# A change to a kernel

A Trainium2 kernel in raw Bass. Each change is traced through the code before it is run; then its result is given, and at the end why.

## The inputs

From the reference program:

~~~python
kernel_name = 'mk_sandwich_d1_jaxref_r4_687e42'
~~~

The reference program's inputs, by name, type and shape:

~~~text
L0_attn_x: float32 [8, 512, 256]
L0_attn_W_in: float32 [1088, 256]
L0_attn_dw_weight: float32 [512, 4]
L0_attn_dw_bias: float32 [512]
L0_attn_W_bc: float32 [4096, 512]
L0_attn_W_out: float32 [256, 512]
L0_attn_skip: float32 [512]
L0_attn_A_log: float32 [32, 32]
L0_attn_dt_bias: float32 [32]
L0_ffn_W1: float32 [1024, 256]
L0_ffn_b1: float32 [1024]
L0_ffn_W2: float32 [256, 1024]
L0_ffn_b2: float32 [256]
~~~

## The kernel

This version passes the check below. Parts that the changes do not touch are left out, as marked.

~~~python
from contextlib import ExitStack
import concourse.bass as bass
from concourse import mybir
F32 = mybir.dt.float32
ALU = mybir.AluOpType
ACT = mybir.ActivationFunctionType
AX = mybir.AxisListType
P = 128
B, T, D = 8, 512, 256
TT = T // P
KD = D // P
DI = 512
KI = DI // P
H, N, DH = 32, 32, 16
HP = P // N
HG = H // HP
NJ = 4
# ... lines 18 to 24 stand in the diff
EXP_CAP = 2e4
TINY = 1e-12
class Signal:
    def __init__(self, ctx, nc, name, per, step=1, credited=True):
        self.sem, self.per, self.step = ctx.enter_context(nc.semaphore(name)), per, step
        self.given = per if credited else 0
    def at(self, b, item):
        return (b * self.per + self.given + item + 1) * self.step
class Own:
    def __init__(self, sem):
        self.sem, self.n = sem, 0
    def one(self):
        self.n += 1
        return 1
# ... lines 39 to 42 left out
def project(nc, a, dram):
    with ExitStack() as ctx:
        def sb(name, shape):
            return ctx.enter_context(nc.sbuf_tensor(name, shape, F32))
        def sem(name):
            return ctx.enter_context(nc.semaphore(name))
        ident = sb("p_ident", [P, P])
# ... lines 50 to 62 left out
        conv = sb("conv", [P, KI, T])
        val = sb("val", [P, KI, T])
        gate = sb("gate", [P, KI, T])
# ... lines 66 to 76 stand in the diff
        ps_w = [ctx.enter_context(nc.psum_tensor(f"ps_w{k}", [P, T], F32)) for k in range(BANKS)]
        ps_l = ctx.enter_context(nc.psum_tensor("ps_l", [P, T], F32))
# ... lines 79 to 84 stand in the diff
        xn_ready = sig("xn_ready", TT)
        var_ready = sig("var_ready", 1)
        sd_ready = sig("sd_ready", 1)
# ... lines 88 to 109 left out
        with nc.Block() as block:
            @block.sync
            def _(sp):
                for dst, src in ((ident, a["ident"]), (taps, a["taps"]), (dw_bias, a["dw_bias"]),
                                 (skip, a["skip"]), (dt_bias, a["dt_bias"])):
                    sp.dma_start(dst.ap(), src).then_inc(consts_in, 16)
                sp.dma_start(w_in.ap(), a["w_inT"].rearrange("(k p) o -> p k o", p=P)).then_inc(consts_in, 16)
                for s in (compact_in, steps_stored, val_stored, gate_stored, svg_stored, u_stored):
                    sp.sem_inc(s.sem, s.given * s.step)
                with sp.Fori(0, B) as b:
                    sp.wait_ge(logit_ready.sem, logit_ready.at(b, 0))
                    for n in range(2):
                        sp.dma_start(compact[:, n, :], logits[n * H:(n + 1) * H, :].rearrange("h (c t) -> h c t", c=TT)
                                     ).then_inc(compact_in.sem, compact_in.step)
                    sp.wait_ge(gate_ready.sem, gate_ready.at(b, KI - 1))
                    sp.dma_start(dram["gateT"][b], gate.ap()).then_inc(gate_stored.sem, gate_stored.step)
                    sp.wait_ge(val_ready.sem, val_ready.at(b, KI - 1))
                    sp.dma_start(dram["valT"][b], val.ap()).then_inc(val_stored.sem, val_stored.step)
                    sp.wait_ge(steps_ready.sem, steps_ready.at(b, 0))
                    for name, src in (("n_alpha", n_alpha.ap()), ("beta", beta.ap()), ("dt", dt.ap()),
# ... lines 130 to 136 stand in the diff
                    sp.wait_ge(u_ready.sem, u_ready.at(b, TT - 1))
                    sp.dma_start(dram["u"][b], u.ap()).then_inc(u_stored.sem, u_stored.step)
                for s in (steps_stored, val_stored, gate_stored, svg_stored, u_stored):
                    sp.wait_ge(s.sem, s.at(B - 1, s.per - 1))
            @block.gpsimd
            def _(pool):
                with pool.Fori(0, B) as b:
# ... lines 144 to 146 left out
            def _(pe):
                for s in (xT_made, logit_made, tile_made, u_made):
                    pe.sem_inc(s.sem, s.given * s.step)
                pe.wait_ge(consts_in, 96)
                def transpose_xn(b):
                    pe.wait_ge(xn_ready.sem, xn_ready.at(b, TT - 1))
                    pe.wait_ge(xnT_ready.sem, xnT_ready.at(b, -1))
                    for k in range(KD):
                        for t in range(TT):
                            mm = pe.transpose(ps_x[k][:, t * P:(t + 1) * P], xn[:, t, k * P:(k + 1) * P], ident.ap())
                    mm.then_inc(xT_made.sem, xT_made.step)
                def tile(b, i):
# ... lines 159 to 164 left out
                    col = (DI + i * P) if i < KI else (i - KI) * P
                    for k in range(KD):
                        mm = pe.matmul(ps_w[i % BANKS].ap(), w_in[:, k, col:col + P], xnT[:, k, :],
                                       start=(k == 0), stop=(k == KD - 1))
                    mm.then_inc(tile_made.sem, tile_made.step)
                def body(b, last):
                    pe.wait_ge(xnT_ready.sem, xnT_ready.at(b, KD - 1))
                    pe.wait_ge(logit_ready.sem, logit_ready.at(b, -1))
                    for k in range(KD):
                        mm = pe.matmul(ps_l[0:2 * H, :], w_in[:, k, 2 * DI:2 * DI + 2 * H], xnT[:, k, :],
# ... lines 175 to 181 left out
                    for t in range(TT):
                        pe.wait_ge(val_ready.sem, val_ready.at(b, KI - 1))
                        pe.wait_ge(u_ready.sem, u_ready.at(b, t - 2))
                        for k in range(KI):
                            mm = pe.transpose(ps_u[t % 2][:, k * P:(k + 1) * P], val[:, k, t * P:(t + 1) * P], ident.ap())
# ... lines 187 to 239 left out
            def _(dve):
# ... lines 241 to 285 left out
                def step_sizes(b):
                    dve.wait_ge(one_ez_ready.sem, one_ez_ready.at(b, 0))
                    dve.wait_ge(steps_stored.sem, steps_stored.at(b, -1))
                    dve.tensor_scalar(kd.ap(), w.ap(), 1.0, TINY, ALU.subtract, ALU.max).then_inc(own.sem, own.one())
                    dve.wait_ge(own.sem, own.n)
                    dve.reciprocal(dt.ap(), kd.ap()).then_inc(own.sem, own.one())
                    dve.wait_ge(own.sem, own.n)
                    dve.tensor_tensor(dt.ap(), dt.ap(), ez.ap(), ALU.mult).then_inc(own.sem, own.one())
                    dve.wait_ge(exps_ready.sem, exps_ready.at(b, 2))
                    dve.tensor_scalar(kd.ap(), ek.ap(), 1.0, 1.0 / K_MAX, ALU.add, ALU.mult).then_inc(own.sem, own.one())
                    dve.wait_ge(own.sem, own.n)
                    dve.tensor_tensor(dt.ap(), dt.ap(), lz.ap(), ALU.mult).then_inc(own.sem, own.one())
                    dve.reciprocal(kd.ap(), kd.ap()).then_inc(own.sem, own.one())
                    dve.wait_ge(own.sem, own.n)
                    dve.tensor_scalar(dt.ap(), dt.ap(), DT_MIN, DT_MAX, ALU.max, ALU.min).then_inc(own.sem, own.one())
                    dve.wait_ge(own.sem, own.n)
                    dve.tensor_tensor(kd.ap(), kd.ap(), dt.ap(), ALU.mult).then_inc(own.sem, own.one())
# ... lines 303 to 312 stand in the diff
                    dve.wait_ge(own.sem, own.n)
                    dve.tensor_tensor(gd.ap(), n_alpha.ap(), beta.ap(), ALU.mult).then_inc(steps_ready.sem, steps_ready.step)
                def body(b, last):
                    if not last:
                        layernorm(b + 1)
# ... lines 318 to 324 left out
                    for i in range(KI):
                        dve.wait_ge(val_ready.sem, val_ready.at(b, i))
                        dve.scalar_tensor_tensor(out=svg[:, i, :], in0=val[:, i, :], scalar=skip[:, i:i + 1],
                                                 in1=gate[:, i, :], op0=ALU.mult, op1=ALU.mult).then_inc(svg_ready.sem, svg_ready.step)
# ... lines 329 to 335 left out
                over_rows(dve, body)
def mix(nc, a, dram):
# ... lines 338 to 346 stand in the diff
        def ps(name):
            return ctx.enter_context(nc.psum_tensor("m_ps_" + name, [P, T], F32))
        def sem(name):
            return ctx.enter_context(nc.semaphore("m_" + name))
        def sig(name, per, step=1, credited=True):
            return Signal(ctx, nc, "m_" + name, per, step, credited)
# ... lines 353 to 367 stand in the diff
        raw = [sb(f"raw{s}", [P, NJ, T]) for s in range(2)]
        sq = sb("sq", [P, 2, T])
        scale = sb("scale", [P, NJ, T])
        rows_ = sb("rows", [P, T])
        compact = sb("compact", [P, SEG])
        factor = sb("factor", [P, SEG])
        k = [sb(f"k{s}", [P, 2, T]) for s in range(2)]
# ... lines 375 to 395 stand in the diff
        val_in = sig("val_in", 1, 16)
        u_in = [sig(f"u_in{s}", HG // 2, 16) for s in range(2)]
# ... lines 398 to 407 left out
        a_made = sig("a_made", HG * NJ)
        raw_ready = sig("raw_ready", HG * NJ)
        sq_ready = sig("sq_ready", HG * NJ)
        sums_made = sig("sums_made", HG * NJ)
# ... lines 412 to 415 left out
        scale_in = sig("scale_in", HG * HP, 16)
        scaled = sig("scaled", HG)
# ... lines 418 to 449 stand in the diff
                def heads(name, b, h, groups):
                    return dram[name][b].rearrange("(g h) t -> h g t", h=HP)[h, groups]
                def load_u(b, group):
                    heads_of_group = slice(group * HP * DH, (group + 1) * HP * DH)
                    sp.dma_start(u[:, group % 2], dram["u"][b][:, :, heads_of_group]
                                 ).then_inc(u_in[group % 2].sem, u_in[group % 2].step)
                def load_n_alpha(b, half):
                    groups = slice(half * HALF, (half + 1) * HALF)
                    for h in range(HP):
                        sp.dma_start(shear[h * N:(h + 1) * N, 1, groups, :],
                                     spread(heads("n_alpha", b, h, groups))).then_inc(n_alpha_in[half].sem, n_alpha_in[half].step)
                def load_beta(b, group):
                    for h in range(HP):
                        sp.dma_start(shear[h * N:(h + 1) * N, 0, group, :],
                                                           spread(dram["beta"][b, group * HP + h])).then_inc(beta_in[group].sem, beta_in[group].step)
                def load_e_end(b):
                    for h in range(HP):
                        sp.dma_start(e_end[h * N:(h + 1) * N, 0, :, :], spread(heads("e_end", b, h, slice(0, HG)))).then_inc(e_end_in.sem, e_end_in.step)
# ... lines 468 to 471 left out
                                     spread(dram["gd"][b, group * HP + h])).then_inc(d.sem, d.step)
# ... lines 473 to 508 left out
                def body(b, last):
                    for group in range(HG):
# ... lines 511 to 515 left out
                        if not last:
# ... lines 517 to 519 left out
                            if group == LAST - 1:
                                sp.wait_ge(a_made.sem, a_made.at(b, HG * NJ - 1))
                                sp.dma_start(valT.ap(), dram["valT"][b + 1]).then_inc(val_in.sem, val_in.step)
                            load_beta(b + 1, group)
                        if not (last and group >= LAST - 1):
                            sp.wait_ge(coef_ready.sem, coef_ready.at(b, group))
                            load_gd(*((b, group + 2) if group < LAST - 1 else (b + 1, group + 2 - HG)))
                        if ahead:
                            sp.wait_ge(y_made.sem, y_made.at(b, group - 1))
# ... lines 529 to 531 left out
                    if not last:
                        load_e_end(b + 1)
                over_rows(sp, body)
            @block.tensor
            def _(pe):
                for s in (a_made, sums_made, g_made, kT_made, dX_made, y_made):
                    pe.sem_inc(s.sem, s.given * s.step)
                pe.wait_ge(consts_in, 80)
                pe.wait_ge(const_set, 5)
                def products(b, group, js):
                    for j in js:
# ... lines 543 to 546 left out
                        for kt in range(KI):
                            mm = pe.matmul(ps_a[j % 2].ap(), w_bc[:, j, kt, :], valT[:, kt, :],
                                           start=(kt == 0), stop=(kt == KI - 1))
                        mm.then_inc(a_made.sem, a_made.step)
                        if j:
                            sum_squares(b, group, j - 1)
                def sum_squares(b, group, j):
                    pe.wait_ge(sq_ready.sem, sq_ready.at(b, group * NJ + j))
# ... lines 555 to 607 stand in the diff
                                heads = slice(h * N, (h + 1) * N)
# ... lines 609 to 615 stand in the diff
                inner(0, 0, True)
                def body(b, last):
                    for group in range(HG):
                        more = not (last and group >= LAST - 1)
# ... lines 620 to 624 left out
                        if not (last and group == LAST):
# ... lines 626 to 628 left out
            def _(act):
# ... lines 630 to 643 left out
                def evacuate(b, group, j, loads=True):
# ... lines 645 to 647 left out
                    act.wait_ge(a_made.sem, a_made.at(b, group * NJ + j))
                    act.wait_ge(sums_made.sem, sums_made.at(b, group * NJ + j - 2))
                    act.activation(sq[:, j % 2, :], ps_a[j % 2].ap(), ACT.Square).then_inc(sq_ready.sem, sq_ready.step)
                    act.activation(raw[s][:, j, :], ps_a[j % 2].ap(), ACT.Copy).then_inc(raw_ready.sem, raw_ready.step)
# ... lines 652 to 654 left out
                def norms(b, group):
                    act.wait_ge(sums_made.sem, sums_made.at(b, group * NJ + NJ - 1))
                    act.wait_ge(compact_in.sem, compact_in.at(b, group * NJ - 1))
                    act.activation(rows_.ap(), ps_s.ap(), ACT.Sqrt).then_inc(norm_ready.sem, norm_ready.step)
                def copy_kT(b, group):
# ... lines 660 to 666 stand in the diff
                    act.activation(y.ap(), ps_y.ap(), ACT.Copy).then_inc(y_ready.sem, y_ready.step)
                    act.wait_ge(y_ready.sem, y_ready.at(b, group))
                    for h in range(HP):
                        act.dma_start(dram["yT"][b, group, h * DH:(h + 1) * DH, :],
                                      y[h * N:h * N + DH, :]).then_inc(y_stored.sem, y_stored.step)
# ... lines 672 to 721 left out
            def _(dve):
                for s in (stepped, sum_ready, rows_ready, scaled, raw_used, k_ready, q_ready, g_ready, dX_ready,
                          coef_ready, X_ready):
                    dve.sem_inc(s.sem, s.given * s.step)
                dve.memset(one.ap(), 1.0).then_inc(const_set, 1)
                dve.memset(e_end.ap(), 1.0).then_inc(const_set, 1)
                dve.memset(factor.ap(), 1.0).then_inc(const_set, 1)
                dve.memset(ps_y.ap(), 0.0).then_inc(const_set, 1)
                dve.memset(carry.ap(), 1.0).then_inc(const_set, 1)
                own = Own(own_dve)
                dve.wait_ge(const_set, 5)
                dve.memset(carry[:, :, 0:1], 0.0).then_inc(own.sem, own.one())
                for row in range(2):
                    for comp in range(2):
                        dve.memset(psi[:, row, comp, :, :, 0:1], 1.0 if row == comp else 0.0).then_inc(own.sem, own.one())
                dve.wait_ge(own.sem, own.n)
# ... lines 738 to 746 stand in the diff
                    dve.wait_ge(beta_scaled.sem, beta_scaled.at(b, half * HALF + HALF - 1))
                    dve.wait_ge(stepped.sem, stepped.at(b, half - 1))
                    dve.wait_ge(raw_used.sem, raw_used.at(b - 1, half * HALF + HALF - 1))
                    dve.wait_ge(coef_ready.sem, coef_ready.at(b - 1, half * HALF + HALF - 1))
                def step_psi(b, half, first, last):
                    for i in range(first, last):
                        t = i // 2
                        if i:
# ... lines 755 to 761 stand in the diff
                                                    prod[:, :, ::-1, :], ALU.add)
                            ins.then_inc(steps.sem, steps.one()) if t < C - 1 else ins.then_inc(stepped.sem, stepped.step)
                def step_rows(b, half, t):
                    before = steps.n
                    for row in range(2):
                        if t:
                            dve.wait_ge(steps.sem, before if row else before - 1)
                        dve.tensor_tensor(prod[:, row], psi_t[half][:, row, :, :, t], shear_t[half][:, :, :, t],
                                          ALU.mult).then_inc(steps.sem, steps.one())
                    for row in range(2):
                        dve.wait_ge(steps.sem, before + 1 + row)
                        ins = dve.tensor_tensor(psi_t[half][:, row, :, :, t + 1], psi_t[half][:, row, :, :, t],
                                                prod[:, row, ::-1, :], ALU.add)
                        ins.then_inc(steps.sem, steps.one()) if row == 0 or t < C - 1 else ins.then_inc(stepped.sem, stepped.step)
# ... lines 776 to 786 left out
                def scales(b, group, between):
                    dve.wait_ge(compact_in.sem, compact_in.at(b, (group + 1) * NJ - 1))
                    dve.tensor_scalar(compact.ap(), compact.ap(), NORM_EPS, None, ALU.add).then_inc(own.sem, own.one())
                    between(1)
                    dve.wait_ge(own.sem, own.n)
                    dve.reciprocal(compact.ap(), compact.ap()).then_inc(own.sem, own.one())
                    between(1)
                    dve.wait_ge(factor_in.sem, factor_in.at(b, 3 * (group + 1) - 1))
                    dve.wait_ge(own.sem, own.n)
                    dve.tensor_tensor(compact.ap(), compact.ap(), factor.ap(), ALU.mult).then_inc(rows_ready.sem, rows_ready.step)
                    between(1)
                start_psi(0, 0)
                for t in range(C):
                    if t == C // 2:
                        scales(0, 0, lambda n: None)
                    step_rows(0, 0, t)
                log_sum(0, 0)
                clear_counts()
                def body(b, last):
                    dve.wait_ge(e_end_in.sem, e_end_in.at(b, HP - 1))
                    for group in range(HG):
# ... lines 808 to 814 stand in the diff
                            nonlocal done
                            n = min(n, end_at - done)
                            if n and done == 0:
# ... lines 818 to 834 stand in the diff
                        b_scaled = own.n
                        advance(1)
                        dve.wait_ge(raw_ready.sem, raw_ready.at(b, group * NJ + 3))
                        dve.tensor_tensor(r4[:, 2:4, :], r4[:, 2:4, :], scale[:, 2:4, :], ALU.mult).then_inc(scaled.sem, scaled.step)
# ... lines 839 to 845 stand in the diff
                        kz_made = own.n
                        advance(1)
                        dve.tensor_tensor(by_chunk(kt), over_rows_of(r4[:, 1, :]),
                                          psi[:, :, 1, group, :, 1:], ALU.mult).then_inc(own.sem, own.one())
                        kx_made = own.n
                        advance(1)
                        dve.wait_ge(scaled.sem, scaled.at(b, group))
                        dve.wait_ge(det_ready.sem, det_ready.at(b, group))
                        dve.tensor_tensor(r4[:, 2:4, :], r4[:, 2:4, :],
                                          det[s].ap().unsqueeze(1).to_broadcast([P, 2, T]), ALU.mult).then_inc(own.sem, own.one())
                        c_scaled = own.n
                        advance(1)
                        dve.wait_ge(own.sem, kx_made)
                        dve.tensor_tensor(k[s].ap(), k[s].ap(), kt.ap(), ALU.add).then_inc(k_ready.sem, k_ready.step)
                        advance(1)
                        dve.wait_ge(own.sem, c_scaled)
                        dve.wait_ge(k_ready.sem, k_ready.at(b, group))
                        dve.tensor_tensor(by_chunk(kt), over_rows_of(r4[:, 2, :]),
                                          psi[:, :, 1, group, :, 1:], ALU.mult).then_inc(own.sem, own.one())
                        advance(1)
                        dve.tensor_tensor(by_chunk(q[s])[:, ::-1], over_rows_of(r4[:, 3, :]),
                                          psi[:, :, 0, group, :, 1:], ALU.mult).then_inc(raw_used.sem, raw_used.step)
                        cz_made = own.n
                        advance(1)
                        dve.wait_ge(own.sem, cz_made)
                        dve.wait_ge(raw_used.sem, raw_used.at(b, group))
                        dve.tensor_tensor(q[s][:, 0, :], kt[:, 1, :], q[s][:, 0, :], ALU.subtract).then_inc(own.sem, own.one())
                        advance(1)
# ... lines 874 to 910 stand in the diff
                                advance(1)
                                dve.wait_ge(own.sem, v_made)
                            into = V.ap() if c else dX[:, 0]
                            dve.tensor_tensor(cross.ap(), coef[:, :, :, c].unsqueeze(3).to_broadcast([P, 2, 2, DH]),
                                              into.unsqueeze(1).to_broadcast([P, 2, 2, DH]), ALU.mult).then_inc(own.sem, own.one())
                            cross_made = own.n
                            advance(1)
                            dve.wait_ge(own.sem, cross_made)
# ... lines 919 to 928 stand in the diff
    F32R = mybir.dt.float32r
    with ExitStack() as ctx:
        def sb(name, shape, dt=F32):
            return ctx.enter_context(nc.sbuf_tensor("f_" + name, shape, dt))
        def sem(name):
            return ctx.enter_context(nc.semaphore("f_" + name))
        def sig(name, per, step=1, credited=True):
            return Signal(ctx, nc, "f_" + name, per, step, credited)
        ident = sb("ident", [P, P])
# ... lines 938 to 949 left out
        half = sb("half", [P, 2])
# ... lines 951 to 970 left out
        ps_o = [ctx.enter_context(nc.psum_tensor(f"f_ps_o{k}", [P, 2, D], F32)) for k in range(2)]
        ps_x = [ctx.enter_context(nc.psum_tensor(f"f_ps_x{k}", [P, T], F32)) for k in range(KD)]
        ps_h = [ctx.enter_context(nc.psum_tensor(f"f_ps_h{k}", [P, T], F32)) for k in range(2)]
        ps_2 = [ctx.enter_context(nc.psum_tensor(f"f_ps_2{k}", [P, 2, D], F32)) for k in range(2)]
        consts_in = sem("consts_in")
        weights_in = sem("weights_in")
        const_set = sem("const_set")
        sums_made = sem("sums_made")
# ... lines 979 to 995 left out
        g_ready = sig("g_ready", KF)
# ... lines 997 to 1011 left out
        with nc.Block() as block:
# ... lines 1013 to 1057 left out
            def _(pe):
# ... lines 1059 to 1061 left out
                def project_out(b, s, t):
# ... lines 1063 to 1065 left out
                    for k in range(KI):
                        mm = pe.matmul(ps_o[t // 2][:, t % 2, :], y[s][:, k, t * P:(t + 1) * P], w_out[:, k, :],
# ... lines 1068 to 1070 left out
                def transpose_xn(b):
                    pe.wait_ge(xn_ready.sem, xn_ready.at(b, 0))
                    pe.wait_ge(xl_ready.sem, xl_ready.at(b, -1))
                    for k in range(KD):
                        for t in range(TT):
                            mm = pe.transpose(ps_x[k][:, t * P:(t + 1) * P], xn[:, t, k * P:(k + 1) * P], ident.ap())
# ... lines 1077 to 1086 left out
                def body(b, s, i, left):
                    pe.wait_ge(xl_ready.sem, xl_ready.at(b, KD - 1))
                    for f in range(KF):
                        pe.wait_ge(g_ready.sem, g_ready.at(b, f - 2))
                        for k in range(KD):
                            for part in (xh, xl):
                                mm = pe.matmul(ps_h[f % 2].ap(), t1[:, k, f * P:(f + 1) * P], part[:, k, :],
# ... lines 1094 to 1102 left out
                    for t in range(TT):
                        for f in range(KF):
                            for part in (gh, gl):
                                mm = pe.matmul(ps_2[t // 2][:, t % 2, :], part[:, f, t * P:(t + 1) * P], t2[:, f, :],
                                               start=(f == 0 and part is gh), stop=(f == KF - 1 and part is gl),
                                               skip_group_check=True)
# ... lines 1109 to 1162 left out
            def _(dve):
# ... lines 1164 to 1232 left out
                def body(b, s, i, left):
# ... lines 1234 to 1254 left out
                    dve.reciprocal(rstd[2].ap(), sd[2].ap()).then_inc(own.sem, own.one())
# ... lines 1256 to 1259 left out
                    dve.tensor_tensor(res.ap(), x1[s].ap(), o2.ap(), ALU.add).then_inc(res_ready.sem, res_ready.step)
# ... lines 1261 to 1263 left out
                rows(dve, body)
def build(nc, a, out):
    def scratch(name, *shape):
# ... lines 1267 to 1273 stand in the diff
    }
    project(nc, a, dram)
    mix(nc, a, dram)
    ffn(nc, a, dram, out)
_OUTS = [((B, T, D), "float32")]
def kernel(L0_attn_x, L0_attn_W_in, L0_attn_dw_weight, L0_attn_dw_bias, L0_attn_W_bc, L0_attn_W_out, L0_attn_skip,
# ... lines 1280 to 1287 left out
    steps = w_in[2 * DI:].reshape(H, 2, D)
# ... lines 1289 to 1313 left out
~~~

## The check

Each version is built for the chip and then run in the instruction-level simulator with its race detector on. The run must end, and the outputs must be finite and agree with the reference within bounds. A version can fail by a data race, a semaphore race, a deadlock, NaN or inf, wrong values, a read of memory that it has not written, or a refusal by the build. The simulator fills memory that was never written with NaN and refuses most reads of bytes that still belong to an earlier tile.

## Change 1, to the kernel above

~~~diff
--- before.py
+++ after.py
@@ -18,7 +18,9 @@
 TAPS = 4
 FF = 1024
 KF = FF // P
-C = P
+C = 64
+NC = T // C
+PAIRS = NC // 2
 LN_EPS = 1e-5
 NORM_EPS = 1e-8
 DT_MIN, DT_MAX, K_MAX = 1e-4, 0.1, 0.5
@@ -66,11 +68,11 @@
         svg = sb("svg", [P, KI, T])
         u = sb("p_u", [P, TT, DI])
         logits = sb("logits", [2 * H, T])
-        compact = sb("p_compact", [P, 2, C])
+        compact = sb("p_compact", [P, 2, P])
         ez, ek, lz, w, dt, kd, zero, e_inv, n_alpha, beta = (
-            sb(name, [P, C]) for name in ("ez", "ek", "lz", "w", "dt", "kd", "zero", "e_inv", "n_alpha", "beta"))
-        gd = sb("gd", [P, C])
-        E = sb("E", [P, C + 1])
+            sb(name, [P, P]) for name in ("ez", "ek", "lz", "w", "dt", "kd", "zero", "e_inv", "n_alpha", "beta"))
+        gd = sb("gd", [P, P])
+        E = sb("E", [P, 2, C + 1])
         eps = sb("p_eps", [P, 1])
         ps_x = [ctx.enter_context(nc.psum_tensor(f"ps_x{k}", [P, T], F32)) for k in range(KD)]
         BANKS = 3
@@ -79,6 +81,8 @@
         ps_u = [ctx.enter_context(nc.psum_tensor(f"ps_u{k}", [P, T], F32)) for k in range(2)]
         def sig(name, per, step=1, credited=True):
             return Signal(ctx, nc, "p_" + name, per, step, credited)
+        def halves(v):
+            return v.ap().rearrange("p (c t) -> p c t", c=2)
         consts_in = sem("p_consts_in")
         const_set = sem("p_const_set")
         x_in = sig("x_in", 1, 16, credited=False)
@@ -130,7 +134,7 @@
                                       ("e_inv", e_inv.ap()), ("gd", gd.ap())):
                         sp.dma_start(dram[name][b].rearrange("h (c t) -> (h c) t", c=TT), src
                                      ).then_inc(steps_stored.sem, steps_stored.step)
-                    sp.dma_start(dram["e_end"][b].rearrange("h (c o) -> (h c) o", o=1), e_inv[:, C - 1:C]
+                    sp.dma_start(dram["e_end"][b].rearrange("h (c o) -> (h c) o", o=2), halves(e_inv)[:, :, C - 1]
                                  ).then_inc(steps_stored.sem, steps_stored.step)
                     sp.wait_ge(svg_ready.sem, svg_ready.at(b, KI - 1))
                     sp.dma_start(dram["svgT"][b], svg.ap()).then_inc(svg_stored.sem, svg_stored.step)
@@ -303,10 +307,12 @@
                     dve.wait_ge(own.sem, own.n)
                     dve.tensor_scalar(kd.ap(), kd.ap(), 1.0, None, ALU.add).then_inc(own.sem, own.one())
                     dve.wait_ge(own.sem, own.n)
-                    dve.tensor_tensor_scan(E[:, 1:], kd.ap(), zero.ap(), 1.0, ALU.mult, ALU.add).then_inc(own.sem, own.one())
-                    dve.wait_ge(own.sem, own.n)
-                    dve.reciprocal(e_inv.ap(), E[:, 1:]).then_inc(own.sem, own.one())
-                    dve.tensor_tensor(beta.ap(), dt.ap(), E[:, 0:C], ALU.mult).then_inc(own.sem, own.one())
+                    for c in range(2):
+                        dve.tensor_tensor_scan(E[:, c, 1:], halves(kd)[:, c, :], halves(zero)[:, c, :], 1.0,
+                                               ALU.mult, ALU.add).then_inc(own.sem, own.one())
+                    dve.wait_ge(own.sem, own.n)
+                    dve.reciprocal(halves(e_inv), E[:, :, 1:]).then_inc(own.sem, own.one())
+                    dve.tensor_tensor(halves(beta), halves(dt), E[:, :, 0:C], ALU.mult).then_inc(own.sem, own.one())
                     dve.wait_ge(own.sem, own.n)
                     dve.scalar_tensor_tensor(out=n_alpha.ap(), in0=dt.ap(), scalar=-1.0, in1=e_inv.ap(),
                                              op0=ALU.mult, op1=ALU.mult).then_inc(own.sem, own.one())
@@ -338,9 +344,7 @@
     LAST = HG - 1
     HALF = HG // 2
     SEG = NJ * HP * T // P
-    STEPS = (33, 33, 33, 29)
-    MID_STEPS, LATE_STEPS = 18, 6
-    assert sum(STEPS) == C
+    STEPS = C // HALF
     with ExitStack() as ctx:
         def sb(name, shape):
             return ctx.enter_context(nc.sbuf_tensor("m_" + name, shape, F32))
@@ -353,15 +357,14 @@
         ident = sb("ident", [P, P])
         head_sum = sb("head_sum", [P, N])
         causal = sb("causal", [P, C])
-        head_block = sb("head_block", [P, HP, DH])
-        carry = sb("carry", [P, TT, C])
+        carry = sb("carry", [P, NC, C])
         A = sb("A", [P, HG])
         nA = sb("nA", [P, HG])
         one = sb("one", [P, 1])
-        psi = sb("psi", [P, 2, 2, HG, TT, C + 1])
+        psi = sb("psi", [P, 2, 2, HG, NC, C + 1])
         shear = sb("shear", [P, 2, HG, T])
-        prod = sb("prod", [P, 2, 2, HALF * TT])
-        e_end = sb("e_end", [P, 2, HG, TT])
+        prod = sb("prod", [P, 2, 2, HALF * NC])
+        e_end = sb("e_end", [P, 2, HG, NC])
         w_bc = sb("w_bc", [P, NJ, KI, P])
         valT = sb("valT", [P, KI, T])
         u = sb("u", [P, 2, TT, HP * DH])
@@ -375,21 +378,20 @@
         q = [sb(f"q{s}", [P, 2, T]) for s in range(2)]
         det = [sb(f"det{s}", [P, T]) for s in range(2)]
         kt = sb("kt", [P, 2, T])
-        g = sb("g", [P, HP, T])
-        kT = sb("kT", [P, 2, (TT - 1) * P])
-        dX = sb("dX", [P, TT - 1, 2, DH])
-        X = sb("X", [P, TT - 1, 2, DH])
+        g = sb("g", [P, HP, PAIRS * C])
+        kT = sb("kT", [P, 2, T])
+        dX = sb("dX", [P, NC - 1, 2, DH])
+        X = sb("X", [P, NC - 1, 2, DH])
         cross = sb("cross", [P, 2, 2, DH])
         V = sb("V", [P, 2, DH])
-        end = sb("end", [P, 2, TT])
-        coef = sb("coef", [P, 2, 2, TT])
+        end = sb("end", [P, 2, NC])
+        coef = sb("coef", [P, 2, 2, NC])
         y = sb("y", [P, T])
         ps_a = [ps(f"a{n}") for n in range(2)]
         ps_s = ps("s")
-        ps_g = [ps(f"g{n}") for n in range(HP)]
+        ps_g = ctx.enter_context(nc.psum_tensor("m_ps_g", [P, HP, T], F32))
         ps_y = ps("y")
-        KW = (TT - 1) * P
-        ps_dX = ps_y[:, 0:(TT - 1) * 2 * DH]
+        ps_dX = ps_y[:, 0:(NC - 1) * 2 * DH]
         consts_in = sem("consts_in")
         const_set = sem("const_set")
         w_in = [sig(f"w_in{j}", HG, 16) for j in range(NJ)]
@@ -418,32 +420,34 @@
         raw_used = sig("raw_used", HG)
         k_ready = sig("k_ready", HG)
         q_ready = sig("q_ready", HG)
-        g_made = sig("g_made", HG * HP)
-        g_ready = sig("g_ready", HG * HP)
+        g_made = sig("g_made", HG)
+        g_ready = sig("g_ready", HG * 2)
         kT_made = sig("kT_made", HG * 2)
         kT_ready = sig("kT_ready", HG * 2)
         dX_made = sig("dX_made", HG)
         dX_ready = sig("dX_ready", HG)
         coef_ready = sig("coef_ready", HG)
-        X_ready = sig("X_ready", HG * (TT - 1))
+        X_ready = sig("X_ready", HG * (NC - 1))
         y_made = sig("y_made", HG)
         y_ready = sig("y_ready", HG)
         y_stored = sig("y_stored", HG * HP, 16)
         steps_dve, own_dve = sem("steps_dve"), sem("own_dve")
         def chunks(v):
-            return v.rearrange("p (c t) -> p c t", c=TT)
+            return v.rearrange("p (c t) -> p c t", c=NC)
         def by_chunk(v):
-            return v.ap().rearrange("p r (c t) -> p r c t", c=TT)
+            return v.ap().rearrange("p r (c t) -> p r c t", c=NC)
         def over_rows_of(v):
-            return chunks(v).unsqueeze(1).to_broadcast([P, 2, TT, C])
+            return chunks(v).unsqueeze(1).to_broadcast([P, 2, NC, C])
         def spread(src, parts=N):
             return src.unsqueeze(0).to_broadcast([parts, *src.shape])
         with nc.Block() as block:
             @block.sync
             def _(sp):
-                for dst, name in ((ident, "ident"), (head_sum, "head_sum"), (causal, "causal"), (A, "a_log")):
+                for dst, name in ((ident, "ident"), (head_sum, "head_sum"), (A, "a_log")):
                     sp.dma_start(dst.ap(), a[name]).then_inc(consts_in, 16)
-                sp.dma_start(head_block.ap().rearrange("p h d -> p (h d)"), a["head_block"]).then_inc(consts_in, 16)
+                for odd in range(2):
+                    half = slice(odd * C, (odd + 1) * C)
+                    sp.dma_start(causal[half, :], a["causal"][half, half]).then_inc(consts_in, 16)
                 for s in (*w_in, val_in, *u_in, *n_alpha_in, *beta_in, *gd_in, e_end_in, factor_in, compact_in, rows_stored,
                           scale_in):
                     sp.sem_inc(s.sem, s.given * s.step)
@@ -555,53 +559,62 @@
                     pe.wait_ge(norm_ready.sem, norm_ready.at(b, group - 1))
                     pe.matmul(ps_s[j * N:(j + 1) * N, :], head_sum.ap(), sq[:, j % 2, :],
                               start=True, stop=True, skip_group_check=True).then_inc(sums_made.sem, sums_made.step)
+                def rows_of(c):
+                    return slice(c % 2 * C, (c % 2 + 1) * C)
                 def scores(s):
-                    for c in range(TT):
-                        cols = slice(c * C, (c + 1) * C)
+                    for c in range(NC):
+                        cols, into = slice(c * C, (c + 1) * C), slice(c // 2 * C, (c // 2 + 1) * C)
                         for part in range(2):
                             for h in range(HP):
                                 heads = slice(h * N, (h + 1) * N)
-                                mm = pe.matmul(ps_g[h][:, cols], k[s][heads, part, cols], q[s][heads, part, cols],
+                                mm = pe.matmul(ps_g[rows_of(c), h, into], k[s][heads, part, cols], q[s][heads, part, cols],
                                                start=(part == 0), stop=(part == 1), skip_group_check=True)
-                                if c == TT - 1 and part == 1:
-                                    mm.then_inc(g_made.sem, g_made.step)
+                    mm.then_inc(g_made.sem, g_made.step)
+                def chunk_states(s, odd):
+                    for c in range(odd, NC - 1, 2):
+                        for part in range(2):
+                            for h in range(HP):
+                                col, heads = (c * 2 + part) * DH, slice(c // 2 * P + h * N, c // 2 * P + (h + 1) * N)
+                                mm = pe.matmul(ps_y[h * N:(h + 1) * N, col:col + DH], kT[rows_of(c), part, heads],
+                                               u[rows_of(c), s, c // 2, h * DH:(h + 1) * DH], start=True, stop=True,
+                                               skip_group_check=True)
+                    return mm
                 def inner(b, group, ahead):
                     s = group % 2
                     pe.wait_ge(k_ready.sem, k_ready.at(b, group))
-                    pe.wait_ge(g_ready.sem, g_ready.at(b, group * HP - 1))
+                    pe.wait_ge(g_ready.sem, g_ready.at(b, group * 2 - 1))
                     for part in range(2):
-                        for c in range(TT - 1):
-                            mm = pe.transpose(ps_g[part][:, c * P:(c + 1) * P],
-                                              k[s][:, part, c * C:(c + 1) * C], ident.ap())
+                        for pair in range(PAIRS):
+                            mm = pe.transpose(ps_g[:, part, pair * P:(pair + 1) * P],
+                                              k[s][:, part, pair * P:(pair + 1) * P], ident.ap())
                         mm.then_inc(kT_made.sem, kT_made.step)
                     if ahead:
                         sum_squares(b, group + 1, NJ - 1)
                     pe.wait_ge(kT_ready.sem, kT_ready.at(b, group * 2 + 1))
                     pe.wait_ge(u_in[s].sem, u_in[s].at(b, group // 2))
                     pe.wait_ge(y_ready.sem, y_ready.at(b, group - 1))
-                    for c in range(TT - 1):
-                        for part in range(2):
-                            for h in range(HP):
-                                col = (c * 2 + part) * DH
-                                mm = pe.matmul(ps_y[h * N:(h + 1) * N, col:col + DH],
-                                               kT[:, part, c * P + h * N:c * P + (h + 1) * N],
-                                               u[:, s, c, h * DH:(h + 1) * DH], start=True, stop=True,
-                                               skip_group_check=True)
-                    mm.then_inc(dX_made.sem, dX_made.step)
+                    pe.wait_ge(consts_in, 80)
+                    chunk_states(s, 0)
                     pe.wait_ge(q_ready.sem, q_ready.at(b, group))
                     scores(s)
+                    chunk_states(s, 1).then_inc(dX_made.sem, dX_made.step)
+                def inner_outputs(s, odd):
+                    for c in range(odd, NC, 2):
+                        for h in range(HP):
+                            mm = pe.matmul(ps_y[h * N:h * N + DH, c * C:(c + 1) * C],
+                                           u[rows_of(c), s, c // 2, h * DH:(h + 1) * DH],
+                                           g[rows_of(c), h, c // 2 * C:(c // 2 + 1) * C],
+                                           start=(c == 0), stop=True, skip_group_check=True)
+                    return mm
                 def outputs(b, group):
                     s = group % 2
-                    pe.wait_ge(g_ready.sem, g_ready.at(b, group * HP + HP - 1))
+                    pe.wait_ge(g_ready.sem, g_ready.at(b, group * 2 + 1))
                     pe.wait_ge(dX_ready.sem, dX_ready.at(b, group))
-                    for c in range(TT):
-                        cols = slice(c * C, (c + 1) * C)
-                        if c == TT - 1:
-                            pe.wait_ge(X_ready.sem, X_ready.at(b, (group + 1) * (TT - 1) - 1))
-                        for h in range(HP):
-                            pe.matmul(ps_y[h * N:h * N + DH, cols], u[:, s, c, h * DH:(h + 1) * DH], g[:, h, cols],
-                                      start=(c == 0), stop=False, skip_group_check=True)
-                    for c in range(1, TT):
+                    pe.wait_ge(consts_in, 80)
+                    inner_outputs(s, 0)
+                    pe.wait_ge(X_ready.sem, X_ready.at(b, (group + 1) * (NC - 1) - 1))
+                    pe.wait_ge(consts_in, 80)
+                    for c in range(1, NC):
                         cols = slice(c * C, (c + 1) * C)
                         for part in range(2):
                             for h in range(HP):
@@ -609,7 +622,7 @@
                                 mm = pe.matmul(ps_y[h * N:h * N + DH, cols], X[heads, c - 1, part, :],
                                                q[s][heads, part, cols], start=False, stop=(part == 1),
                                                skip_group_check=True)
-                    mm.then_inc(y_made.sem, y_made.step)
+                    inner_outputs(s, 1).then_inc(y_made.sem, y_made.step)
                 products(0, 0, range(NJ))
                 sum_squares(0, 0, NJ - 1)
                 products(0, 1, range(NJ))
@@ -660,7 +673,7 @@
                     for part in range(2):
                         act.wait_ge(kT_made.sem, kT_made.at(b, group * 2 + part))
                         act.wait_ge(dX_made.sem, dX_made.at(b, group - 1))
-                        act.activation(kT[:, part, :], ps_g[part][:, 0:KW], ACT.Copy).then_inc(kT_ready.sem, kT_ready.step)
+                        act.activation(kT[:, part, :], ps_g[:, part, :], ACT.Copy).then_inc(kT_ready.sem, kT_ready.step)
                 def store_y(b, group):
                     act.wait_ge(y_made.sem, y_made.at(b, group))
                     act.wait_ge(y_stored.sem, y_stored.at(b, group * HP - 1))
@@ -738,9 +751,9 @@
                 dve.sem_clear(own.sem)
                 own.n = 0
                 steps = Own(steps_dve)
-                psi_t = [psi.ap().rearrange("p r k g c t -> p r k (g c) t")[:, :, :, n * HALF * TT:(n + 1) * HALF * TT, :]
+                psi_t = [psi.ap().rearrange("p r k g c t -> p r k (g c) t")[:, :, :, n * HALF * NC:(n + 1) * HALF * NC, :]
                          for n in range(2)]
-                shear_t = [shear.ap().rearrange("p k g (c t) -> p k (g c) t", c=TT)[:, :, n * HALF * TT:(n + 1) * HALF * TT, :]
+                shear_t = [shear.ap().rearrange("p k g (c t) -> p k (g c) t", c=NC)[:, :, n * HALF * NC:(n + 1) * HALF * NC, :]
                            for n in range(2)]
                 def start_psi(b, half):
                     dve.wait_ge(n_alpha_in[half].sem, n_alpha_in[half].at(b, HP - 1))
@@ -755,7 +768,7 @@
                             dve.wait_ge(steps.sem, steps.n)
                         if i % 2 == 0:
                             dve.tensor_tensor(prod.ap(), psi_t[half][:, :, :, :, t],
-                                              shear_t[half][:, :, :, t].unsqueeze(1).to_broadcast([P, 2, 2, HALF * TT]),
+                                              shear_t[half][:, :, :, t].unsqueeze(1).to_broadcast([P, 2, 2, HALF * NC]),
                                               ALU.mult).then_inc(steps.sem, steps.one())
                         else:
                             ins = dve.tensor_tensor(psi_t[half][:, :, :, :, t + 1], psi_t[half][:, :, :, :, t],
@@ -808,7 +821,7 @@
                         s = group % 2
                         r4 = raw[s]
                         psi_b, half, slot = (b, 1, group) if group < HALF else (b + 1, 0, group - HALF)
-                        done, end_at = 2 * sum(STEPS[:slot]), 2 * sum(STEPS[:slot + 1])
+                        done, end_at = 2 * slot * STEPS, 2 * (slot + 1) * STEPS
                         if last and half == 0:
                             done = end_at
                         def advance(n):
@@ -818,17 +831,6 @@
                                 start_psi(psi_b, half)
                             step_psi(psi_b, half, done, done + n)
                             done += n
-                        def advance_rows(n):
-                            nonlocal done
-                            if done < end_at:
-                                advance(done % 2)
-                            for i in range(min(n, end_at - done) // 2):
-                                if i == 0:
-                                    dve.wait_ge(steps.sem, steps.n)
-                                if done == 0:
-                                    start_psi(psi_b, half)
-                                step_rows(psi_b, half, done // 2)
-                                done += 2
                         dve.wait_ge(scale_in.sem, scale_in.at(b, (group + 1) * HP - 1))
                         dve.wait_ge(raw_ready.sem, raw_ready.at(b, group * NJ + 1))
                         dve.tensor_tensor(r4[:, 0:2, :], r4[:, 0:2, :], scale[:, 0:2, :], ALU.mult).then_inc(own.sem, own.one())
@@ -839,7 +841,7 @@
                         advance(1)
                         dve.wait_ge(own.sem, b_scaled)
                         dve.wait_ge(kT_made.sem, kT_made.at(b, 2 * (group - 2) + 1))
-                        dve.wait_ge(g_made.sem, g_made.at(b, (group - 1) * HP - 1))
+                        dve.wait_ge(g_made.sem, g_made.at(b, group - 2))
                         dve.wait_ge(y_made.sem, y_made.at(b, group - 2))
                         dve.tensor_tensor(by_chunk(k[s]), over_rows_of(r4[:, 0, :]),
                                           psi[:, :, 0, group, :, 0:C], ALU.mult).then_inc(own.sem, own.one())
@@ -874,37 +876,33 @@
                         dve.tensor_tensor(q[s][:, 1, :], q[s][:, 1, :], kt[:, 0, :], ALU.subtract).then_inc(q_ready.sem, q_ready.step)
                         advance(1)
                         det_end = chunks(det[s].ap())[:, :, C - 1]
-                        dve.tensor_tensor(end.ap(), det_end.unsqueeze(1).to_broadcast([P, 2, TT]), e_end[:, :, group, :],
+                        dve.tensor_tensor(end.ap(), det_end.unsqueeze(1).to_broadcast([P, 2, NC]), e_end[:, :, group, :],
                                           ALU.mult).then_inc(own.sem, own.one())
                         end_made = own.n
                         advance(1)
                         dve.wait_ge(own.sem, end_made)
                         dve.tensor_tensor(coef.ap(), psi[:, ::-1, ::-1, group, :, C].rearrange("p r k c -> p k r c"),
-                                          end.ap().unsqueeze(2).to_broadcast([P, 2, 2, TT]),
+                                          end.ap().unsqueeze(2).to_broadcast([P, 2, 2, NC]),
                                           ALU.mult).then_inc(coef_ready.sem, coef_ready.step)
                         advance(1)
-                        def mask(h):
-                            dve.wait_ge(g_made.sem, g_made.at(b, group * HP + h))
-                            dve.wait_ge(y_made.sem, y_made.at(b, group - 1))
-                            dve.tensor_tensor(chunks(g[:, h, :]), chunks(ps_g[h].ap()),
-                                              causal.ap().unsqueeze(1).to_broadcast([P, TT, C]),
+                        if not (last and group == LAST):
+                            scales(b, group + 1, advance)
+                        dve.wait_ge(y_made.sem, y_made.at(b, group - 1))
+                        for two in range(2):
+                            heads = slice(two * 2, two * 2 + 2)
+                            dve.wait_ge(g_made.sem, g_made.at(b, group))
+                            dve.tensor_tensor(g[:, heads, :].rearrange("p h (c t) -> p h c t", c=PAIRS),
+                                              ps_g[:, heads, 0:PAIRS * C].rearrange("p h (c t) -> p h c t", c=PAIRS),
+                                              causal.ap().unsqueeze(1).unsqueeze(1).to_broadcast([P, 2, PAIRS, C]),
                                               ALU.mult).then_inc(g_ready.sem, g_ready.step)
                             advance(1)
-                        advance_rows(MID_STEPS)
-                        for h in range(2):
-                            mask(h)
-                        advance_rows(LATE_STEPS)
-                        if not (last and group == LAST):
-                            scales(b, group + 1, advance)
                         dve.wait_ge(dX_made.sem, dX_made.at(b, group))
                         dve.tensor_copy(dX.ap().rearrange("p c r d -> p (c r d)"), ps_dX).then_inc(dX_ready.sem, dX_ready.step)
                         advance(1)
-                        for h in range(2, HP):
-                            mask(h)
                         dve.wait_ge(dX_ready.sem, dX_ready.at(b, group))
                         dve.wait_ge(coef_ready.sem, coef_ready.at(b, group))
                         dve.wait_ge(y_made.sem, y_made.at(b, group - 1))
-                        for c in range(TT - 1):
+                        for c in range(NC - 1):
                             if c:
                                 dve.tensor_tensor(V.ap(), dX[:, c], X[:, c - 1], ALU.add).then_inc(own.sem, own.one())
                                 v_made = own.n
@@ -919,10 +917,10 @@
                             flat = cross.ap().rearrange("p o i d -> p (o i) d")
                             dve.tensor_tensor(X[:, c], flat[:, 0:4:3], flat[:, 1:3], ALU.subtract).then_inc(X_ready.sem, X_ready.step)
                             advance(1)
-                            dve.wait_ge(X_ready.sem, X_ready.at(b, group * (TT - 1) + c))
+                            dve.wait_ge(X_ready.sem, X_ready.at(b, group * (NC - 1) + c))
                         if not (last and group == LAST):
                             log_sum(b, group + 1)
-                        advance_rows(end_at - done)
+                        advance(end_at - done)
                     clear_counts()
                 over_rows(dve, body)
 def ffn(nc, a, dram, out):
@@ -1267,7 +1265,7 @@
         return nc.dram_tensor("scratch_" + name, shape, F32, kind="Internal").ap()
     dram = {
         "n_alpha": scratch("n_alpha", B, H, T), "beta": scratch("beta", B, H, T), "dt": scratch("dt", B, H, T),
-        "e_inv": scratch("e_inv", B, H, T), "gd": scratch("gd", B, H, T), "e_end": scratch("e_end", B, H, TT),
+        "e_inv": scratch("e_inv", B, H, T), "gd": scratch("gd", B, H, T), "e_end": scratch("e_end", B, H, NC),
         "valT": scratch("valT", B, P, KI, T), "gateT": scratch("gateT", B, P, KI, T),
         "svgT": scratch("svgT", B, P, KI, T), "u": scratch("u", B, P, TT, DI),
         "norm": scratch("norm", 2, NJ * HP, T), "yT": scratch("yT", B, HG, HP * DH, T),
~~~

### Trace

**Step 1. Hunks in order.**
- Constants: `C` 128→64, `NC = 8`, `PAIRS = 4`.
- project buffers: `compact`, the ten row buffers and `gd` keep width 128 by naming `P`; `E` becomes `[P, 2, 65]`.
- `halves` views 128 columns as 2×64. The `e_end` store becomes `[P, 2]` with step 64.
- `step_sizes`: two scans, with 3-D reciprocal and beta.
- mix: `STEPS = C // HALF`; `head_block` dropped; `carry`, `psi`, `prod`, `e_end`, `g`, `kT`, `dX`, `X`, `end`, `coef` reshaped; `ps_g` is one four-bank tensor.
- Signals `g_made` (HG), `g_ready` (HG*2), `X_ready` (HG*7); views by `NC`; causal loaded in two halves.
- PE: `scores`, `chunk_states`, `inner`, `inner_outputs`, `outputs`. ACT: `copy_kT` width 512.
- DVE: `advance_rows` removed, `k` wait changed, `scales` moved ahead of two masks, carry loop of 7.
- DRAM `e_end` becomes `[B, H, NC]`.

**Step 2. Project layout.** Row p = h*4 + c holds 128 times, so half o is chunk 2c+o. The destination `"h (c o) -> (h c) o", o=2` has shape [128, 2] and names chunk 2c+o; the source `halves(e_inv)[:, :, C - 1]` takes columns 63 and 127. Shapes and order agree. The last dimension is strided; the Trainium skill's DMA page treats that as one descriptor per element, a cost only.

**Step 3. Scans.** For c=0 and 1, `E[:, c, 1:]` takes 64 columns from `halves(kd)[:, c, :]` with seed 1.0. Both increment `own`, and the next `dve.wait_ge(own.sem, own.n)` covers both before `reciprocal(halves(e_inv), E[:, :, 1:])`. Is everything that beta reads written? It reads `E[:, :, 0:C]`, including `E[:, 0, 0]` and `E[:, 1, 0]`, which no scan writes. Their initial 1.0 is set in the left-out lines. A whole-tensor memset serves the new shape; a memset of `E[:, 0:1]` would now miss `E[:, 1, 0]`. The line is not printed, so this remains a risk and not a finding.

**Step 4. Constants and space.** DMAs on `consts_in`: ident, head_sum, A, and two causal halves are five, so 80, matching `pe.wait_ge(consts_in, 80)`. `a["causal"][half, half]` is a diagonal block, the same triangle for both halves. In SBUF `psi` grows 512 bytes, `prod` 256, `kT` 1024, while `g` shrinks 4096; the other growth is small. PSUM: a takes 2 banks, s 1, g 4, y 1, which is 8.

**Step 5. Scores.** c=0 writes `ps_g[0:64, h, 0:64]`; c=1 `[64:128, h, 0:64]`; c=7 `[64:128, h, 192:256]`. Part 0 starts and part 1 adds, with no other start in that bank and those quadrants between. Could different row tiles meet in a bank? Row tile h always writes bank h, so they do not. Operands start at 32h, and outputs at 0 or 64.

**Step 6. kT and states.** Four transposes fill 512 columns per part, and ACT copies all 512. For c=5: `rows_of` gives 64:128, columns 256+32h, and u index 2: times 320 to 383. That is right. `chunk_states(s, 0)` does 0, 2, 4, 6; the odd call does 1, 3, 5, seven in all, filling 7*32 = 224 columns, the width of `ps_dX`. `dX_made` sits on the last matmul, and matmuls complete in order.

Reuse: transposes wait `g_ready.at(b, group * 2 - 1)`, both earlier masks. Scores follow `kT_ready.at(b, group * 2 + 1)`, so ACT has left banks 0 and 1. ACT overwrites `kT` only after `dX_made.at(b, group - 1)`.

**Step 7. Row tiles 0 and 64 in the bank of ps_y.** The PSUM page warns that writes from different row tiles of one tiling mode into one bank and quadrant collide. Even states use rows 0:64, odd ones 64:128, into the same quadrants. Between them stand `q_ready` and 64 matmuls in 32-row tiles that occupy every row group. Odd states and even outputs are separated by `dX_ready`. Even outputs and the state terms are separated by the wait on `X_ready`.

The state terms and odd outputs have no wait. Quadrant 0 gets rows 0:32, then 64:128, but in different tile sizes, and the measured warning is for one mode. No printed line forces an overlap, yet no semaphore excludes it either. Even outputs and odd outputs are 56 smaller-tile matmuls apart. This is the boldest ordering in the change.

**Step 8. Accumulation in ps_y.** For each h, c=0 with start clears the quadrant's bits over the bank. Columns of c=2, 4, 6 are overwritten. The state terms for c=1..7 overwrite odd columns and add on even ones. Odd outputs then add on columns 1, 3, 5, 7. Chunk 0 has no state term. All sums are complete; `y_made` follows the last.

**Step 9. Masks.** `g_made` is once per group. DVE waits `g_made.at(b, group)` and `y_made.at(b, group - 1)`, then takes heads 0:2 and 2:4, 256 columns each. The operand is [P, 2, 4, 64] with one PSUM input, which is legal. PE waits for `g_ready` index group*2+1 before reading `g`.

**Step 10. Does moving scales close a cycle?** It needs `compact_in` for group+1, fed by norms after `sum_squares(b, group + 1, NJ - 1)`. PE issues that in `inner` before `kT_ready`, needing only `k_ready`, which DVE gave earlier. Formerly scales stood ahead of masks 2 and 3, and every printed wait on `g_ready` needed all masks, so scales could not depend on y of this group then either. dX now needs `q_ready`, also given earlier. No cycle appears in the printed lines.

**Step 11. k reuse.** The old index (group-1)*4-1 is the last matmul of group-2; the new `g_made.at(b, group - 2)` is the same event. At b=0, group 0 the value is 8-2+1 = 7, below the credit of 8. The `kT_made` wait covers the transposes.

**Step 12. psi pacing.** HG=8, HALF=4, STEPS=16. Slot 0 covers half-steps 0..32 and slot 3 ends at 128 = 2*64. `advance(end_at - done)` finishes each slot. The last add increments `stepped`, and `start_psi` waits `stepped` before `prod` is reused. `step_rows` remains for the prologue, and `by_chunk`, `shear_t`, `prod` all carry 8 chunks per group.

**Step 13. Carry loop.** c=0..6 writes `X[:, c]`; the wait index is group*7+c and PE waits (group+1)*7-1. `X` is overwritten only after `y_made.at(b, group - 1)`. `dX`, `coef` and `end` have matching sizes.

**Step 14. Weighing.** No certain fault was found. The riskiest new access is the odd-half `inner_outputs` into the bank of `ps_y`; the 32-row state matmuls placed between the halves, and the waits `X_ready` and `dX_ready`, keep equal-sized row tiles apart. Second is `E[:, 1, 0]`, whose initial write is not printed. The forecast is a pass, with those two reservations.

Verdict before the run: it passes the check (chance of passing: 77 in 100).

### Result

The version was refused by the build.

~~~text
ValueError: Your last dimension for e_inv ap.ap=[[128, 128], [64, 2]] isn't contiguous! This results in O(n) DMAs for 1 element each. Fix or silence with `dma_start(..., allow_slow_non_contiguous=True)` or `with nc.allow_non_contiguous_dma(reason=...)`, which add [1, 1] padding
  line 1309, in kernel: build(nc, a, out)
  line 1273, in build: project(nc, a, dram)
  line 115, in project: @block.sync
  line 137, in _: sp.dma_start(dram["e_end"][b].rearrange("h (c o) -> (h c) o", o=2), halves(e_inv)[:, :, C - 1]
~~~

## Trying a fix

The build refuses line 137, the `e_end` store. `halves(e_inv)[:, :, C - 1]` takes columns 63 and 127 of a 128-column row, so its access pattern is `[[128, 128], [64, 2]]`: 128 partitions, then 2 elements 64 apart. Step 2 of the trace names this strided last dimension but takes it for a cost only; the builder raises ValueError. The repair gives the DMA two adjacent source elements per partition, in one DMA, because the per-row count of `steps_stored` is likely fixed for six stores in a left-out line. A small tile holding the two chunk ends, filled by the Vector engine, supplies that.

~~~diff
--- before.py
+++ after.py
@@ -74,4 +74,5 @@
         gd = sb("gd", [P, P])
         E = sb("E", [P, 2, C + 1])
+        e_last = sb("e_last", [P, 2])
         eps = sb("p_eps", [P, 1])
         ps_x = [ctx.enter_context(nc.psum_tensor(f"ps_x{k}", [P, T], F32)) for k in range(KD)]
@@ -135,5 +136,5 @@
                         sp.dma_start(dram[name][b].rearrange("h (c t) -> (h c) t", c=TT), src
                                      ).then_inc(steps_stored.sem, steps_stored.step)
-                    sp.dma_start(dram["e_end"][b].rearrange("h (c o) -> (h c) o", o=2), halves(e_inv)[:, :, C - 1]
+                    sp.dma_start(dram["e_end"][b].rearrange("h (c o) -> (h c) o", o=2), e_last.ap()
                                  ).then_inc(steps_stored.sem, steps_stored.step)
                     sp.wait_ge(svg_ready.sem, svg_ready.at(b, KI - 1))
@@ -313,4 +314,5 @@
                     dve.wait_ge(own.sem, own.n)
                     dve.reciprocal(halves(e_inv), E[:, :, 1:]).then_inc(own.sem, own.one())
+                    dve.reciprocal(e_last.ap(), E[:, :, C]).then_inc(own.sem, own.one())
                     dve.tensor_tensor(halves(beta), halves(dt), E[:, :, 0:C], ALU.mult).then_inc(own.sem, own.one())
                     dve.wait_ge(own.sem, own.n)
~~~

Both sides of the store become `[P, 2]` with unit last step, and `steps_stored` keeps its count. The new reciprocal is covered by the `own` waits before `steps_ready`; its overwrite in the next row follows the `steps_stored` wait. The tile adds 8 bytes of data per partition. The remaining risk is what the refusal hid: the unprinted first write of `E[:, 1, 0]`, and the row-tile ordering in `ps_y`. A pass is more likely than not. Chance of passing: 69 in 100.

The patched version failed with a data race.

~~~text
PsumBankConflict: PSUM bank conflict (core 0): PE WRITE(m_ps_y) and the earlier PE WRITE(m_ps_y) both use PSUM bank 7, partitions 0-31, and nothing orders them: the earlier instruction is PE instruction #413 and engine PE is only synchronized with PE instructions through #383. PSUM collision: two Tensor Engine matmuls from different row tiles (stationary operands at SBUF partitions 0 and 64, tiling mode 64x32) write the same PSUM bank quadrant (partitions 0-31 and 0-31) without ordering. The PE array runs different row tiles of one tiling mode concurrently; on trn2 this is NRT error 1004 (PSUM_COLLISION) at 4 or more fp32 columns per matmul and silently wrong sums at 1-2 columns. Order the two with a semaphore wait, or put them on different banks. (neuron-cc's scheduler fences such pairs, in a pass concourse does not run; Tile serializes the accesses to each PSUM bank.)
[cut]
~~~

### A second try, on top of the first

The run shows that the first fault is gone: the build takes the `e_end` store, and a PSUM conflict that the refusal hid now shows. Two PE writes to `m_ps_y` use bank 7, partitions 0-31, from row tiles 0 and 64 in mode 64x32. Only the halves chosen by `rows_of(c)` have that shape. PE is synchronized with itself through #383, yet the earlier write is #413. Even and odd `chunk_states` are parted by `q_ready`, even and odd `inner_outputs` by `X_ready`; neither count needs the even matmuls, and `consts_in` at 80 is already reached. Step 7 took intervening matmuls for order. The message does not say which pair it met, so each even half needs an increment on its last matmul and a PE wait before its odd half.

~~~diff
--- before.py
+++ after.py
@@ -434,4 +434,6 @@
         y_ready = sig("y_ready", HG)
         y_stored = sig("y_stored", HG * HP, 16)
+        even_states = sig("even_states", HG, credited=False)
+        even_outputs = sig("even_outputs", HG, credited=False)
         steps_dve, own_dve = sem("steps_dve"), sem("own_dve")
         def chunks(v):
@@ -597,7 +599,8 @@
                     pe.wait_ge(y_ready.sem, y_ready.at(b, group - 1))
                     pe.wait_ge(consts_in, 80)
-                    chunk_states(s, 0)
+                    chunk_states(s, 0).then_inc(even_states.sem, even_states.step)
                     pe.wait_ge(q_ready.sem, q_ready.at(b, group))
                     scores(s)
+                    pe.wait_ge(even_states.sem, even_states.at(b, group))
                     chunk_states(s, 1).then_inc(dX_made.sem, dX_made.step)
                 def inner_outputs(s, odd):
@@ -614,5 +617,5 @@
                     pe.wait_ge(dX_ready.sem, dX_ready.at(b, group))
                     pe.wait_ge(consts_in, 80)
-                    inner_outputs(s, 0)
+                    inner_outputs(s, 0).then_inc(even_outputs.sem, even_outputs.step)
                     pe.wait_ge(X_ready.sem, X_ready.at(b, (group + 1) * (NC - 1) - 1))
                     pe.wait_ge(consts_in, 80)
@@ -625,4 +628,5 @@
                                                q[s][heads, part, cols], start=False, stop=(part == 1),
                                                skip_group_check=True)
+                    pe.wait_ge(even_outputs.sem, even_outputs.at(b, group))
                     inner_outputs(s, 1).then_inc(y_made.sem, y_made.step)
                 products(0, 0, range(NJ))
~~~

Matmuls complete in order, so the last even increment covers its half in every quadrant. Each signal rises once per group in program order and is waited on right after its own increment, so it can neither deadlock nor run ahead; two signals keep states and outputs apart whatever order the left-out lines call them in. Two semaphores are added. Left over are the unprinted first write of `E[:, 1, 0]` and any further conflict behind this one; a pass is likelier. Chance of passing: 75 in 100.

The patched version passed the check.

The run confirms that the patched version passes the check; it was not run on a chip. The patch cures both faults. Both new waits were tried together. "waited on right after its own increment" is false for both: 64 `scores` matmuls, and the `X_ready` wait plus 56 state-term matmuls, stand between. The argument against a deadlock still holds, because each increment comes earlier in PE's own program order than its wait. The `even_outputs` wait could also stand before the state terms.

## Why change 1 failed

The rule that decides the refusal comes from the message: this builder rejects a DMA whose last dimension has several elements and a step above 1, unless it is explicitly allowed. The Trainium skill's DMA page gives the cost of such a dimension, one descriptor per element. Before the change, `e_inv[:, C - 1:C]` held one element per row.

The second fault has its rule in the Trainium skill's PSUM page: TensorE writes from different row tiles of one tiling mode into one bank and quadrant collide when they run at the same time, and software has to order them. Before the change the chunk-state and inner-output matmuls used all 128 rows, so their stationary operands lay in no separate row tiles. With `C = 64` they start at partitions 0 and 64. The increment on the last even matmul works because matmuls complete in order.

On a chip. The build refuses this version, so no program exists and nothing reaches a chip.

The trace in hindsight. Step 2 stood on the first faulty line. It noted that "The last dimension is strided" and closed with "a cost only". That took a cost on the chip as proof that the builder accepts the pattern. Comparing the old slice (count 1) with the new one (step 64, count 2) would have raised the question; the legality of the new operand was never tested.

Step 7 stood on the second fault and named its rule, but claimed too much. `X_ready` comes from DVE and depends on `dX_ready`, not on the even outputs, so that wait does not show that they have finished. `q_ready` likewise proves nothing about the even states. Of the waits behind Step 14's "keep equal-sized row tiles apart", only `dX_ready` holds, between the odd states and the even outputs; the even and odd halves of the states, and those of the outputs, had for the check queue order alone. The check objected to a pair of that kind once the build went through.

Step 3's doubt about `E[:, 1, 0]` is settled by the last run: the patched version keeps the shape of `E` and the read by beta, and it passed in a simulator that fills unwritten memory with NaN. Step 10's "needing only `k_ready`" is short: `inner` waits for the previous group's `g_ready` as well, and `sum_squares` for `sq_ready` and `norm_ready`.

To carry over. When a re-chunking turns a one-column DMA slice into several columns, write out the `[step, count]` pairs of both sides. A last dimension with count above 1 and a step above 1 is refused by this builder unless it is explicitly allowed. When it also splits full-height matmuls into different row tiles of one tiling mode that write one PSUM bank and quadrant, put them on different banks or follow each wait back to the matmuls it proves finished; matmuls that merely stand between are no order to the check.
